# A change to a kernel

A Trainium2 kernel in raw Bass. Each change is traced through the code before it is run; then its result is given, and at the end why.

## The inputs

From the reference program:

~~~python
kernel_name = 'mk_seq_preln_d1_jaxref_r4_5c7816'
_drawn_inputs = setup_inputs
def setup_inputs(seed: int=0):
    np.random.seed(seed)
    _w = jnp.asarray
    def _L0_attn_setup():
        import jax, jax.numpy as jnp
        import numpy as np
        B, S, H = (2, 512, 512)
        NH, HD = (16, H // 16)
        WINDOW = 256
        THETA = 10000.0
        EPS = 1e-06
        def rmsnorm(x, w):
            var = jnp.mean(jnp.square(x), axis=-1, keepdims=True)
            return x * jax.lax.rsqrt(var + EPS) * w
        def rope(x, cos, sin):
            d2 = x.shape[-1] // 2
            x1, x2 = (x[..., :d2], x[..., d2:])
            c = cos[None, :, None, :]
            s = sin[None, :, None, :]
            return jnp.concatenate([x1 * c - x2 * s, x2 * c + x1 * s], axis=-1)
        key = jax.random.key(seed)
        k1, k2, k3 = jax.random.split(key, 3)
        sc = 1.0 / np.sqrt(H)
        return {'hidden_states': jax.random.normal(k1, (B, S, H), dtype=jnp.float32), 'Wqkv': jax.random.normal(k2, (H, 3 * H), dtype=jnp.float32) * sc, 'q_norm_w': jnp.ones((H,), dtype=jnp.float32), 'k_norm_w': jnp.ones((H,), dtype=jnp.float32), 'Wo': jax.random.normal(k3, (H, H), dtype=jnp.float32) * sc}
    _L0_attn_in = _L0_attn_setup()
    def _L0_ffn_setup():
        import jax, jax.numpy as jnp
        import numpy as np
        def ternary_quantize(t, threshold, scale):
            return jnp.where(t > threshold, scale, jnp.where(t < -threshold, -scale, 0.0)).astype(t.dtype)
        key = jax.random.key(seed)
        k1, k2, k3 = jax.random.split(key, 3)
        B, S, D = (4, 1024, 512)
        x = jax.random.normal(k1, (B, S, D), dtype=jnp.float32)
        weight = jax.random.normal(k2, (D, D), dtype=jnp.float32) * 0.02
        rram_variation = jax.random.normal(k3, (D, D), dtype=jnp.float32) * 0.05
        return {'x': x, 'weight': weight, 'rram_variation': rram_variation}
    _L0_ffn_in = _L0_ffn_setup()
    _d = {'L0_attn_hidden_states': _L0_attn_in['hidden_states'], 'L0_attn_Wqkv': _L0_attn_in['Wqkv'], 'L0_attn_q_norm_w': _L0_attn_in['q_norm_w'], 'L0_attn_k_norm_w': _L0_attn_in['k_norm_w'], 'L0_attn_Wo': _L0_attn_in['Wo'], 'L0_ffn_weight': _L0_ffn_in['weight'], 'L0_ffn_rram_variation': _L0_ffn_in['rram_variation']}
    _x0 = _d['L0_attn_hidden_states']
    _d['L0_attn_hidden_states'] = jax.random.normal(jax.random.fold_in(jax.random.key(seed), 1), (1, 2048, 512), dtype=_x0.dtype)
    del _x0
    return _d
def setup_inputs(seed=0):
    import zlib
    import numpy as np
    out = dict(_drawn_inputs(seed))
    spreads = {'L0_attn_q_norm_w': (1.0, 0.2), 'L0_attn_k_norm_w': (1.0, 0.2)}
    factors = {}
    for name, (base, spread) in spreads.items():
        noise = np.random.default_rng([zlib.crc32(name.encode()), seed]).standard_normal(out[name].shape)
        drawn = base * np.exp(spread * noise) if base else spread * noise
        out[name] = jnp.asarray(drawn.astype(out[name].dtype))
    for name, factor in factors.items():
        out[name] = (out[name] * factor).astype(out[name].dtype)
    return out
~~~

## The kernel

This version passes the check below. Parts that the changes do not touch are left out, as marked.

~~~python
from contextlib import ExitStack
import numpy as np
import concourse.bass as bass
from concourse import mybir
F32 = mybir.dt.float32
F32R = mybir.dt.float32r
BF16 = mybir.dt.bfloat16
U32 = mybir.dt.uint32
ALU = mybir.AluOpType
ACT = mybir.ActivationFunctionType
AX_X = mybir.AxisListType.X
P = 128
SEQ, DIM = 2048, 512
HEADS, HEAD_DIM = 16, 32
HALF = HEAD_DIM // 2
WINDOW = 256
TILES = SEQ // P
CHUNKS = DIM // P
GROUP = 512
GT = GROUP // P
GROUPS = SEQ // GROUP
PAIRS = TILES // 2
STEPS = HEADS * PAIRS
STACKED = 3 * HEAD_DIM
MAXROWS = 2
NSTACK = 3
ST_LAG = 10
PV_LAG = 11
# ... lines 29 to 36 left out
    def done(self, instruction):
        return instruction.then_inc(self.sem, 1)
    def wait(self, engine, i):
        if i >= 0:
            engine.wait_ge(self.sem, i + 1)
class Arrivals:
    def __init__(self, sem, parts=1):
        self.sem, self.parts = sem, parts
    def sent(self, instruction):
        return instruction.then_inc(self.sem, 16)
    def wait(self, engine, use):
        if use >= 0:
            engine.wait_ge(self.sem, 16 * self.parts * (use + 1))
def build(nc, x_d, wqkv_d, qkw_d, wo_d, wf_d, rram_d, cos_d, sin_d, ident_d, out_d):
    ctx = ExitStack()
    with ctx:
        def sb(name, shape, dt=F32):
            return ctx.enter_context(nc.sbuf_tensor(name, shape, dt))
        def steps(name):
            return Steps(ctx.enter_context(nc.semaphore(name)))
        def arrivals(name, parts=1):
            return Arrivals(ctx.enter_context(nc.semaphore(name)), parts)
        sum_scr = nc.dram_tensor("sum_scr", [2, HEADS, SEQ // 2], F32, kind="Internal").ap()
        rec_scr = nc.dram_tensor("rec_scr", [2, HEADS, SEQ // 2], F32, kind="Internal").ap()
        qk_scr = nc.dram_tensor("qk_scr", [2, HEADS, 3, HEAD_DIM, SEQ], F32, kind="Internal").ap()
# ... lines 62 to 64 left out
        wqk = region_w[:, 0:8192].rearrange("p (s k n) -> p s k n", s=2, k=CHUNKS)
# ... lines 66 to 72 left out
        region_t = sb("region_t", [P, 8192], F32R)
        x_t = [region_t[:, 4096 * i:4096 * (i + 1)].rearrange("p (s k t) -> p s k t", s=2, k=CHUNKS)
               for i in range(2)]
        wo = region_t[:, 0:4096].rearrange("p (s k n) -> p s k n", s=2, k=CHUNKS)
        wf = region_t[:, 4096:8192].rearrange("p (s k n) -> p s k n", s=2, k=CHUNKS)
        region_o = sb("region_o", [P, 8192])
        qk_raw = region_o[:, 0:4096].rearrange("p (k n) -> p k n", k=CHUNKS)
        v_raw = region_o[:, 4096:6144].rearrange("p (k n) -> p k n", k=CHUNKS)
        rope = region_o[:, 0:2048].rearrange("p (i t) -> p i t", i=4)
        unit = region_o[:, 2048:6144].rearrange("p (i t) -> p i t", i=8)
        square = region_o[:, 6144:7168].rearrange("p (i t) -> p i t", i=2)
        sqsum = region_o[:, 7168:8192].rearrange("p (i t) -> p i t", i=2)
        o_t = region_o[:, :].rearrange("p (c t) -> p c t", c=CHUNKS)
        v = sb("v", [P, TILES, DIM])
        region_m = sb("region_m", [P, 5120])
        x_in = region_m[:, 0:2048].rearrange("p (i n) -> p i n", i=GT)
# ... lines 89 to 91 left out
        o_stage = region_m[:, 3072:4096].rearrange("p (i t) -> p i t", i=2)
        x3 = region_m[:, 0:2048].rearrange("p (i n) -> p i n", i=4)
        x1 = region_m[:, 2048:4096].rearrange("p (i n) -> p i n", i=4)
        y3 = region_m[:, 4096:5120].rearrange("p (i n) -> p i n", i=2)
        normed = sb("normed", [P, 4, GROUP])
        out_stage = normed
        half_h = sb("half_h", [P, 4, GROUP], F32R)
        last_h = region_t[:, 0:2048].rearrange("p (i t) -> p i t", i=4)
        stage_w = sb("stage_w", [P, 2, 1024])
        rec_bc = sb("rec_bc", [P, SEQ])
        last_n = rec_bc[:, :].rearrange("p (i t) -> p i t", i=4)
        diag = sb("diag", [P, 2, GROUP])
        ident = sb("ident", [P, P])
        ident_bf = sb("ident_bf", [P, P], BF16)
        ones = sb("ones", [P, P])
        mask = sb("mask", [P, 2, P])
        qkw = sb("qkw", [P, 8])
        ln_bias = sb("ln_bias", [P, 2])
        stats = sb("stats", [P, GT, 6])
        mean_var = sb("mean_var", [P, GT, 2])
        dev = sb("dev", [P, GT])
        rstd = sb("rstd", [P, GT])
        rms_dev = sb("rms_dev", [P, 2, GT])
        rms_rec = sb("rms_rec", [P, 2, GT])
# ... lines 116 to 121 left out
        below = stage_w[:, 0, 0:DIM].bitcast(BF16).rearrange("p (i n) -> p i n", i=2)
        xq = stage_w[:, 1, 0:DIM].bitcast(BF16).rearrange("p (i n) -> p i n", i=2)
        psum = ctx.enter_context(nc.psum_tensor("psum", [P, 8, 512], F32))
        BANK_XT, BANK_SUMS, BANK_PAIR, BANK_RMS = 0, 1, 2, 6
        BANK_ST, BANK_O = 4, 6
# ... lines 127 to 134 stand in the diff
        a_half = [arrivals(f"a_half{i}", 3) for i in range(4)]
        w_high, w_low = steps("w_high"), steps("w_low")
        bn, aggr, ln_dev, ln_rstd, xhat = (steps(n) for n in ("bn", "aggr", "ln_dev", "ln_rstd", "xhat"))
        xtr, xt_high, xt_low = steps("xtr"), steps("xt_high"), steps("xt_low")
        qk_mm, v_mm, v_out = steps("qk_mm"), steps("v_mm"), steps("v_out")
# ... lines 140 to 142 left out
        a_stack = [[arrivals(f"a_stack{i}{half}", 3) for half in range(2)] for i in range(NSTACK)]
        a_ones = [arrivals(f"a_ones{i}") for i in range(NSTACK)]
        a_rows = [arrivals(f"a_rows{i}") for i in range(2)]
        a_stage = [arrivals(f"a_stage{i}", 3) for i in range(2)]
        a_sums, a_recs, a_bc = arrivals("a_sums"), arrivals("a_recs"), arrivals("a_bc", 4)
        a_wraw = [arrivals(f"a_wraw{i}") for i in range(2)]
        a_wraw2 = [arrivals(f"a_wraw2{i}", 2) for i in range(2)]
# ... lines 150 to 155 left out
        a_x3 = [arrivals(f"a_x3{i}") for i in range(4)]
        a_out = [arrivals(f"a_out{i}") for i in range(4)]
        o_high, o_low, wo_mm, x1_s = steps("o_high"), steps("o_low"), steps("wo_mm"), steps("x1_s")
# ... lines 159 to 165 left out
        def pair_free(engine, n):
# ... lines 167 to 169 left out
            if p < 4:
                roped.wait(engine, 4 * (4 * g + p) + 3)
# ... lines 172 to 182 stand in the diff
            return normed[:, n % 4, :].bitcast(F32R) if n < 8 * GROUPS - 4 else last_n[:, n % 4, :].bitcast(F32R)
        def buffer_free(engine, n):
            if n < 8 * GROUPS - 4:
                a_half[n % 4].wait(engine, n // 4 - 1)
        def low_wait(engine, n):
            if n in LOW_DVE:
                k_low.wait(engine, LOW_DVE.index(n))
# ... lines 190 to 195 left out
        LOW_DVE = [8 * GROUPS - 4, 8 * GROUPS - 3]
# ... lines 197 to 199 left out
        STAGED = {4 * c + 4 + PV_LAG: c for c in range(2 * HEADS)}
        after = {2 * c + half: 32 * c + 28 + PV_LAG + 6 * half for c in range(CHUNKS) for half in range(2)}
        LOAD_SUMS = {n + 2: u for u, n in after.items()}
        RECIP = {n + 5 + 2 * (u % 2): u for u, n in after.items()}
# ... lines 204 to 209 stand in the diff
        @block.sync
        def _(eng):
            def load_x(g):
                for i in range(GT):
                    a_x.sent(eng.dma_start(x_in[:, i, :], x_tiles[GT * g + i]))
            def load_wo(k):
                if k >= 2:
                    wo_low.wait(eng, k - 2)
                a_wraw[k % 2].sent(eng.dma_start(stage_w[:, k % 2, 0:DIM], wo_d[P * k:P * (k + 1), :]))
            def load_trig(g):
                cols = slice(GROUP * g, GROUP * (g + 1))
                a_trig[g % 2].sent(eng.dma_start(trig[:, g % 2, 0, :], cos_d[:, cols]))
                a_trig[g % 2].sent(eng.dma_start(trig[:, g % 2, 1, :], sin_d[:, cols]))
            def store_half(g, c):
                n = 8 * g + c
                qk, hg, half = c // 4, (c // 2) % 2, c % 2
                for s in range(3):
# ... lines 227 to 229 left out
                        low_wait(eng, n)
                    dst = qk_scr[qk, 8 * hg:8 * hg + 8, s, HALF * half:HALF * (half + 1),
# ... lines 232 to 244 stand in the diff
            a_zero.sent(eng.dma_start(ones_scr[MAXROWS:rest, :], rec_bc[0:rest - MAXROWS, :]))
            const_set.wait(eng, 3)
            a_zero.sent(eng.dma_start(ones_scr[0:MAXROWS, :].rearrange("r (b t) -> (r b) t", t=P),
                                      ones[0:MAXROWS * SEQ // P, :]))
            xhat.wait(eng, GT - 1)
            load_x(1)
            for k in range(2):
                load_wo(k)
            for g in range(GROUPS):
                if g + 1 < GROUPS:
                    roped.wait(eng, 16 * (g - 1) + 15)
                    load_trig(g + 1)
                if g:
                    for c in range(4, 8):
                        store_half(g - 1, c)
                if g + 2 < GROUPS:
                    xhat.wait(eng, GT * (g + 1) + 3)
                    load_x(g + 2)
                if g + 1 < GROUPS:
                    for c in range(4):
                        store_half(g, c)
            def load_stack(h, half):
                i = h % NSTACK
                cols = slice(half_from(h), SEQ) if half else slice(0, half_from(h))
# ... lines 269 to 271 left out
                else:
                    rows = P
                    a_zero.wait(eng, 0)
                    if i < 2:
                        qk_mm.wait(eng, 8 * GROUPS - 1)
                    else:
                        v_mm.wait(eng, TILES - 1)
                    if half == 0:
                        a_ones[i].sent(eng.dma_start(f32(k_stack[i][STACKED:P, :]), ones_scr))
# ... lines 281 to 285 left out
            for i in range(2):
                a_half[i].wait(eng, 2 * (GROUPS - 1) - 1)
# ... lines 288 to 290 left out
            for i in range(2):
                a_half[i].wait(eng, 2 * GROUPS - 1)
# ... lines 293 to 298 left out
            for s in range(LAST):
                if s in M_TR:
# ... lines 301 to 303 left out
                    dst = q_stack[h % NSTACK][STACKED:STACKED + MAXROWS, 1024 * half:1024 * (half + 1)]
                    a_rows[c % 2].sent(eng.dma_start(f32(dst), f32(max_rows[:, c % 2, :])))
                if s == 6:
                    load_stack(1, 1)
                if s in (8, 12):
                    load_stack(2, (8, 12).index(s))
                if s in (7, 9, 11, 13):
                    store_half(GROUPS - 1, {7: 6, 9: 7, 11: 2, 13: 3}[s])
                if s == 20:
                    for i in range(2, 4):
                        a_half[i].wait(eng, 2 * GROUPS - 1)
# ... lines 315 to 318 left out
                if s in STAGED:
                    c = STAGED[s]
                    h, half = divmod(c, 2)
# ... lines 322 to 334 stand in the diff
                    a_recs.wait(eng, u)
                    o_done.wait(eng, 2 * (u - 2) + 1)
                    for h in range(4):
                        a_bc.sent(eng.dma_start(
                            rec_bc[HEAD_DIM * h:HEAD_DIM * (h + 1), 1024 * half:1024 * (half + 1)],
                            rec_scr[half, 4 * c + h:4 * c + h + 1, :].to_broadcast([HEAD_DIM, SEQ // 2])))
                if s in LOAD_SUMS:
                    u = LOAD_SUMS[s]
                    c, half = divmod(u, 2)
                    a_stage[half].wait(eng, 4 * c + 3)
                    recd.wait(eng, u - 2)
                    a_sums.sent(eng.dma_start(sums[:, u % 2, :], sum_scr[half, 4 * c:4 * c + 4, :].rearrange(
                        "h (i t) -> (h i) t", t=32)))
                if s in RECIP:
                    u = RECIP[s]
                    c, half = divmod(u, 2)
# ... lines 351 to 361 stand in the diff
                if s + 8 in TERN:
                    k = TERN.index(s + 8)
# ... lines 364 to 367 left out
                    a_wraw2[k % 2].sent(eng.dma_start(stage_w[:, k % 2, 0:DIM], wf_d[P * k:P * (k + 1), :]))
                    a_wraw2[k % 2].sent(eng.dma_start(stage_w[:, k % 2, DIM:2 * DIM], rram_d[P * k:P * (k + 1), :]))
            for t in range(TILES):
                if t + 4 < TILES:
                    load_x3(t + 4)
                if t >= 3:
                    out_s.wait(eng, t - 3)
                    a_out[(t - 3) % 4].sent(eng.dma_start(out_tiles[t - 3], out_stage[:, (t - 3) % 4, :]))
            for t in range(TILES - 3, TILES):
                out_s.wait(eng, t)
                a_out[t % 4].sent(eng.dma_start(out_tiles[t], out_stage[:, t % 4, :]))
            for i in range(4):
                a_out[i].wait(eng, TILES // 4 - 1)
        @block.tensor
        def _(eng):
# ... lines 383 to 411 stand in the diff
                if g == 0:
                    wv_high.wait(eng, CHUNKS - 1)
                    wv_low.wait(eng, CHUNKS - 1)
                j = 0
                for k in range(CHUNKS):
                    for a, b in SPLIT:
                        last = nc.tensor.matmul(psum[:, BANK_PAIR + 2 * (n % 2) + e, :],
                                                x_t[g % 2][:, b, k, P * i:P * (i + 1)],
                                                wv[:, a, k, :], start=(j == 0), stop=(j == 11))
                        j += 1
                v_mm.done(last)
            def sum_squares(g, s):
                sq_added.wait(eng, 6 * g + 3 * s + 2)
                r_dev.wait(eng, 2 * g + s - 1)
                for i in range(GT):
                    last = nc.tensor.matmul(psum[:, BANK_SUMS, i:i + 1], sqsum[:, s, P * i:P * (i + 1)],
                                            ones[:, 0:1], start=True, stop=True)
                sq_mm.done(last)
            def spread_rms(g, s):
                diag_s.wait(eng, GT * (2 * g + s) + GT - 1)
                if g:
                    scaled.wait(eng, 8 * (g - 1) + 4 * s + 3)
                rms_mm.done(nc.tensor.matmul(psum[:, BANK_RMS + s, :], ones[:, :], diag[:, s, :],
                                             start=True, stop=True))
            a_const.wait(eng, 0)
# ... lines 437 to 439 left out
            for g in range(GROUPS):
                xt_high.wait(eng, GT * g + 3)
                xt_low.wait(eng, GT * g + 3)
# ... lines 443 to 456 left out
            def scores(n):
# ... lines 458 to 465 left out
                elif n == 0:
                    r_dev.wait(eng, 2 * GROUPS - 1)
                    xt_low.wait(eng, TILES - 1)
# ... lines 469 to 471 left out
                for e in range(2):
                    qt = 2 * j + e
                    k0 = max(0, qt - 2)
                    last = nc.tensor.matmul(psum[:, 2 * (n % 2) + e, P * (k0 - qt + 2):3 * P],
# ... lines 476 to 486 left out
            def scores_t(n):
# ... lines 488 to 493 left out
                for e in range(2):
# ... lines 495 to 497 left out
                    last = nc.tensor.matmul(psum[:, BANK_ST + e, 0:P * (q1 - kt)],
# ... lines 499 to 501 left out
            def times_v(n):
# ... lines 503 to 505 left out
                if n % 4 == 0:
                    staged.wait(eng, c - 2)
                    if n == 0:
                        scaled.wait(eng, 8 * GROUPS - 1)
                cols = slice(P * (n % 4), P * (n % 4 + 1))
                for b in range(3):
                    for e in range(2):
# ... lines 513 to 517 left out
                        for r, w in ((2 * e, v[:, kt, HEAD_DIM * h:HEAD_DIM * (h + 1)]),
                                     (2 * e + 1, ones[:, 0:HEAD_DIM])):
                            last = nc.tensor.matmul(psum[32 * r:32 * r + 32, BANK_O + c % 2, cols], w, probs,
# ... lines 521 to 523 left out
            for s in range(STEPS + PV_LAG):
                if 0 <= s - ST_LAG < STEPS:
                    scores_t(s - ST_LAG)
                if s < STEPS:
                    scores(s)
                else:
                    if s - 2 < STEPS:
# ... lines 531 to 533 left out
                if s in W_TR:
                    k, d0 = transpose_w(W_TR[s])
                    for e in range(2):
                        last = nc.tensor.transpose(psum[:, 2 * (s % 2) + e, 3 * P:4 * P],
                                                   w_fold[:, k % 2, P * (d0 + e):P * (d0 + e + 1)], ident[:, :])
                    w_tr.done(last)
                if 0 <= s - PV_LAG < STEPS:
                    times_v(s - PV_LAG)
            def project_o(t, chunks):
                g, i = divmod(t, GT)
                if chunks[0] == 0:
                    if t >= 4:
                        x1_s.wait(eng, t - 4)
                    elif t == 0:
                        wo_high.wait(eng, CHUNKS - 1)
# ... lines 549 to 556 stand in the diff
                                                start=(c == 0 and a + b == 0), stop=(c == CHUNKS - 1 and a == 1))
                if chunks[-1] == CHUNKS - 1:
                    wo_mm.done(last)
            def transpose_xq(t):
# ... lines 561 to 564 left out
                for c in range(CHUNKS):
                    last = nc.tensor.transpose(psum[:, BANK_XQ + t % 2, 0:DIM // 2].bitcast(BF16)[:, P * c:P * (c + 1)],
                                               xq[:, t % 2, P * c:P * (c + 1)], ident_bf[:, :])
                xq_tr.done(last)
            def ffn(t):
# ... lines 570 to 574 left out
                else:
                    expd.wait(eng, 2 * STEPS - 1)
                j = 0
                for c in range(CHUNKS):
                    for a in range(2):
                        last = nc.tensor.matmul(psum[:, BANK_FFN + t % 2, :], xq_t[t % 2][:, c, :], wf[:, a, c, :],
                                                start=(j == 0), stop=(j == 7))
                        j += 1
                ffn_mm.done(last)
            m_row.wait(eng, 2 * HEADS - 1)
            for t in range(GT):
                project_o(t, range(CHUNKS - 1))
            for t in range(TILES + 3):
                if t < TILES:
                    project_o(t, range(CHUNKS - 1 if t < GT else 0, CHUNKS))
# ... lines 590 to 594 left out
        def _(eng):
            const_set.wait(eng, 3)
            def ln_sqrt(g):
                aggr.wait(eng, GT * g + 3)
                ln_rstd.wait(eng, g - 1)
                ln_dev.done(nc.scalar.activation(dev[:, :], mean_var[:, :, 1], ACT.Sqrt, bias=ln_bias[:, 0:1]))
            def high_x(t):
                xtr.wait(eng, t)
                g, i = divmod(t, GT)
# ... lines 604 to 610 stand in the diff
                    qk_mm.wait(eng, 8 * g + c)
                    m = 4 * g + p - 1
                    if m >= 0:
                        sq_added.wait(eng, 3 * (m // 2) + (0 if m % 2 == 0 else 2))
                    squared.done(nc.scalar.activation(square[:, half, :],
                                                      psum[:, BANK_PAIR + 2 * ((6 * g + p) % 2) + half, :],
                                                      ACT.Square))
            def rms_sqrt(g, s):
# ... lines 619 to 622 left out
                r_dev.done(nc.scalar.activation(rms_dev[:, s, :], psum[:, BANK_SUMS, 0:GT], ACT.Sqrt,
                                                bias=ln_bias[:, 1:2], scale=1.0 / DIM))
            def evacuate_v(g, p, e):
                t = GT * g + 2 * p + e
                v_mm.wait(eng, t)
                v_out.done(nc.scalar.copy(v[:, t, :], psum[:, BANK_PAIR + 2 * ((6 * g + 4 + p) % 2) + e, :]))
            def high_qk(g, c):
                n = 8 * g + c
                scaled.wait(eng, n)
# ... lines 632 to 642 stand in the diff
                for p in range(4):
                    squares(g, p)
                    if p == 2:
                        rms_sqrt(g, 0)
                    if g + 1 < GROUPS:
                        high_x(GT * (g + 1) + p)
# ... lines 649 to 657 stand in the diff
                    high_qk(g, 2 * e)
                    high_qk(g, 2 * e + 1)
                rms_sqrt(g, 1)
                for e in range(2):
                    evacuate_v(g, 1, e)
                    if g + 1 == GROUPS:
                        high_qk(g, 4 + 2 * e)
                        high_qk(g, 5 + 2 * e)
            def exponentials(n):
                h, j = head_pair(n)
                pv.wait(eng, n - 3)
                if n == 0:
                    xtr.wait(eng, TILES - 1)
                    roped.wait(eng, 16 * GROUPS - 1)
                for e in range(2):
                    st.wait(eng, 2 * n + e)
                    cols = P * min(3, TILES - 2 * j - e)
                    expd.done(nc.scalar.activation(prob[:, n % NPT, e, 0:cols], psum[:, BANK_ST + e, 0:cols],
                                                   ACT.Exp, scale=SCALE))
            def stage(c):
                pv.wait(eng, 4 * c + 3)
                if c >= 2:
                    a_stage[c % 2].wait(eng, c // 2 - 1)
                staged.done(nc.scalar.copy(o_stage[:, c % 2, :], psum[:, BANK_O + c % 2, :]))
            def high_o(g, chunks):
                for c in chunks:
                    o_done.wait(eng, GROUPS * c + g)
                    if g < 2 and c == 0:
                        st.wait(eng, TILES * (HEADS - 2 + g) - 1)
                    if g >= 2:
                        wo_mm.wait(eng, GT * (g - 2) + 3)
                    o_high.done(nc.scalar.copy(o_split[g % 2][:, 0, c, :], o_t[:, c, GROUP * g:GROUP * (g + 1)]))
            for s in range(STEPS + PV_LAG + 2):
                if 0 <= s - ST_LAG < STEPS:
# ... lines 692 to 694 left out
                if s in EARLY_O:
                    high_o(0, [EARLY_O.index(s)])
                if s in WO_S:
                    k = WO_S.index(s)
                    if k == 0:
                        for i in range(4):
# ... lines 701 to 710 stand in the diff
                    dev3.done(nc.scalar.activation(dev[:, t % 4:t % 4 + 1], mean_var[:, t % 4, 1:2], ACT.Sqrt,
                                                   bias=ln_bias[:, 0:1]))
                if 0 <= t - 2 < TILES:
# ... lines 714 to 716 left out
                    xq_out.done(nc.scalar.copy(
                        xq_t[u % 2][:, :, :],
                        psum[:, BANK_XQ + u % 2, 0:DIM // 2].bitcast(BF16).rearrange("p (c t) -> p c t", c=CHUNKS)))
        @block.gpsimd
        def _(eng):
# ... lines 722 to 758 left out
            for g in range(GROUPS):
# ... lines 760 to 765 left out
                for c in range(4):
                    low_qk(g, c)
# ... lines 768 to 774 stand in the diff
                if n + ST_LAG - 2 in EARLY_O:
                    low_o(0, EARLY_O.index(n + ST_LAG - 2))
# ... lines 777 to 781 left out
                if j < PAIRS - 1:
                    far = prob[:, n % NPT, :, 2 * P:3 * P]
# ... lines 784 to 793 stand in the diff
            def ln_stats(g):
                for i in range(GT):
                    a_x.wait(eng, g)
                    xhat.wait(eng, GT * (g - 1) + i)
                    bn.done(vec.bn_stats(stats[:, i, :], x_in[:, i, :]))
                for i in range(GT):
                    bn.wait(eng, GT * g + i)
                    aggr.done(vec.bn_aggr(mean_var[:, i, :], stats[:, i, :]))
            def ln_recip(g):
                ln_dev.wait(eng, g)
                ln_rstd.done(vec.reciprocal(rstd[:, :], dev[:, :]))
            def normalise(t):
                g, i = divmod(t, GT)
                ln_rstd.wait(eng, g)
                xtr.wait(eng, t - 2)
                xhat.done(vec.tensor_scalar(x_hat[:, t % 2, :], x_in[:, i, :], mean_var[:, i, 0:1],
                                            rstd[:, i:i + 1], ALU.subtract, ALU.mult))
            def low_x(t):
# ... lines 812 to 818 stand in the diff
                banks = BANK_PAIR + 2 * ((6 * g + p) % 2)
                squared.wait(eng, 8 * g + 2 * p + 1)
                a_trig[g % 2].wait(eng, g // 2)
                for i, (half, s) in enumerate(((0, 0), (1, 1), (1, 0), (0, 1))):
                    if m:
                        rotated.wait(eng, 2 * (m - 1) + i // 2)
                    roped.done(vec.scalar_tensor_tensor(rope[:, i, :], psum[:, banks + half, :],
                                                        qkw[:, 2 * p + half:2 * p + half + 1],
                                                        trig[:, g % 2, s, :], ALU.mult, ALU.mult))
            def rms_recip(g, s):
                m = 2 * g + s
                r_dev.wait(eng, m)
                r_rec.done(vec.reciprocal(rms_rec[:, s, :], rms_dev[:, s, :]))
# ... lines 832 to 834 left out
                for i in range(GT):
                    diag_s.done(vec.tensor_scalar(diag[:, s, P * i:P * (i + 1)], ident[:, :],
                                                  rms_rec[:, s, i:i + 1], None, ALU.mult))
            def scale_qk(g, c):
# ... lines 839 to 842 left out
                scaled.done(vec.tensor_tensor(f32(low_buffer(n)), unit[:, c, :], psum[:, BANK_RMS + s, :],
                                              ALU.mult))
            def low_w(k):
                for i, (raw, kept) in enumerate(w_halves(k)):
                    w_high.wait(eng, 2 * k + i)
                    w_low.done(vec.tensor_tensor(kept(1), raw, f32(kept(0)), ALU.subtract))
            a_const.wait(eng, 0)
            ident_cast.done(vec.tensor_copy(ident_bf[:, :], ident[:, :]))
            ln_stats(0)
# ... lines 852 to 862 stand in the diff
                if more:
                    ln_stats(g + 1)
                    ln_recip(g + 1)
                    normalise(t)
                    normalise(t + 1)
                for p in range(4):
                    rope_products(g, p)
                    if more:
                        low_x(t + p)
                        if p < 2:
                            normalise(t + 2 + p)
# ... lines 874 to 880 stand in the diff
                                                          ALU.subtract))
                    if p == 2:
# ... lines 883 to 886 left out
            def fill(h):
                if h == 0:
                    r_dev.wait(eng, 2 * GROUPS - 1)
                else:
                    maxed.wait(eng, PAIRS * h - 2)
                filled.done(vec.memset(psum[:, 0:2, 0:P], LOWEST))
            def merge(n):
# ... lines 894 to 898 left out
                merged.done(vec.copy_predicated(psum[:, 2 * (n % 2):2 * (n % 2) + 2, 0:P], mask[:, :, :].bitcast(U32),
                                                psum[:, 2 * (n % 2):2 * (n % 2) + 2, 2 * P:3 * P]))
# ... lines 901 to 913 left out
            def split_maxima(c):
# ... lines 915 to 918 left out
                cols = neg_max[:, h % 2, PAIRS * half:PAIRS * (half + 1)]
# ... lines 920 to 940 left out
            def split_wf(i, s):
                k, d0 = i // 2, 2 * (i % 2)
                w_tr.wait(eng, i)
                for e in range(2):
                    src = psum[:, 2 * (s % 2) + e, 3 * P:4 * P]
# ... lines 946 to 954 left out
            def divide(i):
                c, g = divmod(i, GROUPS)
                cols = slice(GROUP * g, GROUP * (g + 1))
# ... lines 958 to 1064 left out
~~~

## The check

Each version is built for the chip and then run in the instruction-level simulator with its race detector on. The run must end, and the outputs must be finite and agree with the reference within bounds. A version can fail by a data race, a semaphore race, a deadlock, NaN or inf, wrong values, a read of memory that it has not written, or a refusal by the build. The simulator fills memory that was never written with NaN and refuses most reads of bytes that still belong to an earlier tile. The race detector takes semaphore waits and drains, with what follows from them, as order. Queue order serves between TensorE's matmuls and transposes, except in the row-tile case below; on another engine it does not order a compute instruction's write after an earlier compute instruction's read, whatever the distance. It also counts as data races, when nothing orders them, two engines on one PSUM bank and 32-partition quadrant, reads included; two matmuls from different row tiles of one tiling mode into one bank and quadrant; and two Pool instructions in which different Q7 cores both read or both write the same 16 partitions, the cores being counted from each operand's start partition. A wait on an engine's compute instruction covers its earlier compute instructions. Most reads of SBUF or PSUM bytes last written under another tensor's name are refused, padding included.

## Change 1, to the kernel above

~~~diff
--- before.py
+++ after.py
@@ -127,8 +127,9 @@
         BANK_WO, BANK_XQ, BANK_FFN = 0, 6, 4
         zero_set, a_zero = steps("zero_set"), arrivals("a_zero", 3)
         const_set, mask_set, ident_cast = steps("const_set"), steps("mask_set"), steps("ident_cast")
-        a_const = arrivals("a_const", 2)
-        a_w = [[arrivals(f"a_w{part}{k}") for k in range(CHUNKS)] for part in range(2)]
+        a_const = arrivals("a_const")
+        a_wqk = [arrivals(f"a_wqk{p}") for p in range(4)]
+        a_wv = arrivals("a_wv")
         wv_high, wv_low = steps("wv_high"), steps("wv_low")
         a_x = arrivals("a_x", GT)
         a_trig = [arrivals(f"a_trig{i}", 2) for i in range(2)]
@@ -172,11 +173,14 @@
                 squared.wait(engine, 8 * g + 2 * p + 1)
             else:
                 v_out.wait(engine, 4 * g + 2 * (p - 4) + 1)
-        def w_halves(k):
+        def w_halves(p):
             for half in range(2):
-                yield (qk_raw[:, k, :].rearrange("c (g h x f) -> c x g h f", g=4, x=2, f=HALF)[:, half],
-                       lambda s, half=half: wqk[:, s, k, :].rearrange(
-                           "c (g x h f) -> c x g h f", g=4, x=2, f=HALF)[:, half])
+                yield (qk_raw[:, :, 256 * p:256 * (p + 1)].rearrange(
+                           "c k (h x f) -> c x k h f", x=2, f=HALF)[:, half],
+                       lambda s, half=half: wqk[:, s, :, 256 * p + P * half:256 * p + P * (half + 1)].rearrange(
+                           "c k (h f) -> c k h f", f=HALF))
+        def xt_bank(t):
+            return (BANK_XT, BANK_RMS, BANK_RMS + 1, BANK_SUMS)[t] if t < GT else BANK_XT
         def high_buffer(n):
             return half_h[:, n % 4, :] if n < 8 * GROUPS - 4 else last_h[:, n % 4, :]
         def low_buffer(n):
@@ -204,6 +208,8 @@
         SPREAD = {n + 7 + 2 * (u % 2): u for u, n in after.items()}
         DIVIDE = {n + 11 + 2 * (u % 2) + q: 2 * u + q for u, n in after.items() for q in range(2)}
         EARLY_O = [STEPS - 3, STEPS + 1, STEPS + 5]
+        SPLIT_O = [(0, 0), (0, 1), (0, 2), (1, 0), (1, 1), (1, 2), (0, 3), (1, 3)] + [
+            (g, c) for g in (2, 3) for c in range(CHUNKS)]
         LAST = STEPS + 32
         WO_S = [16, 20, 24, 28]
         block = ctx.enter_context(nc.Block())
@@ -232,13 +238,14 @@
                                  GROUP * g:GROUP * (g + 1)]
                     a_half[n % 4].sent(eng.dma_start(dst, f32(high_buffer(n) if high else low_buffer(n))))
             load_x(0)
-            for dst, src in ((ident, ident_d), (qkw, qkw_d)):
-                a_const.sent(eng.dma_start(dst[:, :], src))
-            for k in range(CHUNKS):
-                a_w[0][k].sent(eng.dma_start(qk_raw[:, k, :], wqkv_d[P * k:P * (k + 1), 0:2 * DIM]))
+            a_const.sent(eng.dma_start(ident[:, :], ident_d))
+            w_rows = wqkv_d.rearrange("(k p) n -> p k n", p=P)
+            for p in range(4):
+                cols = slice(256 * p, 256 * (p + 1))
+                a_wqk[p].sent(eng.dma_start(qk_raw[:, :, cols], w_rows[:, :, cols]))
+            a_const.sent(eng.dma_start(qkw[:, :], qkw_d))
             load_trig(0)
-            for k in range(CHUNKS):
-                a_w[1][k].sent(eng.dma_start(v_raw[:, k, :], wqkv_d[P * k:P * (k + 1), 2 * DIM:3 * DIM]))
+            a_wv.sent(eng.dma_start(v_raw, w_rows[:, :, 2 * DIM:3 * DIM]))
             zero_set.wait(eng, 0)
             rest = P - STACKED
             a_zero.sent(eng.dma_start(zero_scr, rec_bc[0:rest, :]))
@@ -322,13 +329,13 @@
                     staged.wait(eng, c)
                     tokens = slice(1024 * half, 1024 * (half + 1))
                     rows = HEAD_DIM * (h % 4)
+                    dst = sum_scr[half, h, :].rearrange("(j e t) -> e j t", e=2, t=P)
+                    src = o_stage[HEAD_DIM:HEAD_DIM + 65:64, c % 2, :].rearrange("p (j t) -> p j t", t=P)
+                    a_stage[c % 2].sent(eng.dma_start(dst, src))
                     for e in range(2):
                         dst = o_t[rows:rows + HEAD_DIM, h // 4, tokens].rearrange("p (j e t) -> p e j t", e=2, t=P)
                         src = o_stage[64 * e:64 * e + HEAD_DIM, c % 2, :].rearrange("p (j t) -> p j t", t=P)
                         a_stage[c % 2].sent(eng.dma_start(dst[:, e], src))
-                    dst = sum_scr[half, h, :].rearrange("(j e t) -> e j t", e=2, t=P)
-                    src = o_stage[HEAD_DIM:HEAD_DIM + 65:64, c % 2, :].rearrange("p (j t) -> p j t", t=P)
-                    a_stage[c % 2].sent(eng.dma_start(dst, src))
                 if s in SPREAD:
                     u = SPREAD[s]
                     c, half = divmod(u, 2)
@@ -351,11 +358,11 @@
                     recd.wait(eng, u)
                     a_recs.sent(eng.dma_start(rec_scr[half, 4 * c:4 * c + 4, :].rearrange("h (i t) -> (h i) t", t=32),
                                               recs[:, u % 2, :]))
-                if s == STEPS + PV_LAG + 1:
+                if s in (STEPS + PV_LAG + 1, STEPS + PV_LAG + 3):
                     expd.wait(eng, 2 * STEPS - 1)
                     selected.wait(eng, 2 * STEPS - HEADS - 1)
                     pv.wait(eng, STEPS - 1)
-                    for t in range(4):
+                    for t in ((0, 1) if s == STEPS + PV_LAG + 1 else (2, 3)):
                         load_x3(t)
                 if s + 6 in WO_S[2:]:
                     load_wo(WO_S.index(s + 6))
@@ -383,29 +390,27 @@
             SPLIT = ((0, 0), (0, 1), (1, 0))
             def transpose_x(t):
                 xhat.wait(eng, t)
-                xt_high.wait(eng, t - 1)
-                xt_low.wait(eng, t - 1)
+                if t >= GT:
+                    xt_high.wait(eng, t - 1)
+                    xt_low.wait(eng, t - 1)
                 for k in range(CHUNKS):
-                    last = nc.tensor.transpose(psum[:, BANK_XT, P * k:P * (k + 1)],
+                    last = nc.tensor.transpose(psum[:, xt_bank(t), P * k:P * (k + 1)],
                                                x_hat[:, t % 2, P * k:P * (k + 1)], ident[:, :])
                 xtr.done(last)
             def project_qk(g, p):
                 n = 6 * g + p
                 pair_free(eng, n)
-                order = [(half, k) for half in range(2) for k in range(CHUNKS)]
-                if n == 0:
-                    order = [(half, k) for k in range(CHUNKS) for half in range(2)]
-                for half, k in order:
-                    if n == 0 and half == 0:
-                        w_high.wait(eng, 2 * k + 1)
-                        w_low.wait(eng, 2 * k + 1)
-                    for a, b in SPLIT:
-                        w = wqk[:, a, k, 256 * p + P * half:256 * p + P * (half + 1)]
-                        last = nc.tensor.matmul(psum[:, BANK_PAIR + 2 * (n % 2) + half, :], w,
-                                                x_t[g % 2][:, b, k, :], start=(k == 0 and a + b == 0),
-                                                stop=(k == CHUNKS - 1 and a == 1))
-                    if k == CHUNKS - 1:
-                        qk_mm.done(last)
+                for half in range(2):
+                    if g == 0:
+                        w_high.wait(eng, 2 * p + half)
+                        w_low.wait(eng, 2 * p + half)
+                    for k in range(CHUNKS):
+                        for a, b in SPLIT:
+                            w = wqk[:, a, k, 256 * p + P * half:256 * p + P * (half + 1)]
+                            last = nc.tensor.matmul(psum[:, BANK_PAIR + 2 * (n % 2) + half, :], w,
+                                                    x_t[g % 2][:, b, k, :], start=(k == 0 and a + b == 0),
+                                                    stop=(k == CHUNKS - 1 and a == 1))
+                    qk_mm.done(last)
             def project_v(g, p, e):
                 n, i = 6 * g + 4 + p, 2 * p + e
                 pair_free(eng, n)
@@ -549,8 +554,8 @@
                         wo_low.wait(eng, CHUNKS - 1)
                         maxed.wait(eng, STEPS - 1)
                 for c in chunks:
-                    o_high.wait(eng, CHUNKS * g + c)
-                    o_low.wait(eng, CHUNKS * g + c)
+                    o_high.wait(eng, SPLIT_O.index((g, c)))
+                    o_low.wait(eng, SPLIT_O.index((g, c)))
                     for a, b in SPLIT:
                         last = nc.tensor.matmul(psum[:, BANK_WO + t % 4, :],
                                                 o_split[g % 2][:, a, c, P * i:P * (i + 1)], wo[:, b, c, :],
@@ -604,7 +609,7 @@
                 if g >= 2:
                     v_mm.wait(eng, GT * (g - 2) + 3)
                 xt_high.done(nc.scalar.copy(x_t[g % 2][:, 0, :, P * i:P * (i + 1)],
-                                            psum[:, BANK_XT, :].rearrange("p (k t) -> p k t", k=CHUNKS)))
+                                            psum[:, xt_bank(t), :].rearrange("p (k t) -> p k t", k=CHUNKS)))
             def squares(g, p):
                 for half in range(2):
                     c = 2 * p + half
@@ -632,11 +637,14 @@
                 buffer_free(eng, n)
                 q_high.done(nc.scalar.copy(high_buffer(n), f32(low_buffer(n))))
             ln_sqrt(0)
-            for k in range(CHUNKS):
-                high_x(k)
-                a_w[0][k].wait(eng, 0)
-                for raw, kept in w_halves(k):
+            def high_w(p):
+                a_wqk[p].wait(eng, 0)
+                for raw, kept in w_halves(p):
                     w_high.done(nc.scalar.copy(kept(0), raw))
+            high_w(0)
+            for t in range(GT):
+                high_x(t)
+            high_w(1)
             for g in range(GROUPS):
                 if g + 1 < GROUPS:
                     ln_sqrt(g + 1)
@@ -649,9 +657,11 @@
                     if p < 2 and g:
                         high_qk(g - 1, 4 + 2 * p)
                         high_qk(g - 1, 5 + 2 * p)
-                    if p == 1 and g == 0:
+                    if p < 2 and g == 0:
+                        high_w(2 + p)
+                    if p == 2 and g == 0:
+                        a_wv.wait(eng, 0)
                         for k in range(CHUNKS):
-                            a_w[1][k].wait(eng, 0)
                             wv_high.done(nc.scalar.copy(wv[:, 0, k, :], v_raw[:, k, :]))
                 for e in range(2):
                     evacuate_v(g, 0, e)
@@ -701,10 +711,12 @@
                             a_half[i].wait(eng, 2 * GROUPS - 1)
                     a_wraw[k % 2].wait(eng, k // 2)
                     wo_high.done(nc.scalar.copy(wo[:, 0, k, :], stage_w[:, k % 2, 0:DIM]))
+            high_o(1, range(CHUNKS - 1))
             high_o(0, [CHUNKS - 1])
+            high_o(1, [CHUNKS - 1])
             for t in range(TILES + 2):
                 if t < TILES:
-                    if t % GT == 1 and t // GT + 1 < GROUPS:
+                    if t % GT == 1 and 1 < t // GT + 1 < GROUPS:
                         high_o(t // GT + 1, range(CHUNKS))
                     aggr3.wait(eng, t)
                     rstd3.wait(eng, t - 4)
@@ -768,7 +780,7 @@
             for c in range(4, 8):
                 low_qk(GROUPS - 1, c)
             def low_o(g, c):
-                o_high.wait(eng, CHUNKS * g + c)
+                o_high.wait(eng, SPLIT_O.index((g, c)))
                 o_low.done(nc.gpsimd.tensor_tensor(o_split[g % 2][:, 1, c, :], o_t[:, c, GROUP * g:GROUP * (g + 1)],
                                                    f32(o_split[g % 2][:, 0, c, :]), ALU.subtract))
             for n in range(STEPS):
@@ -784,10 +796,8 @@
                     selected.done(nc.gpsimd.affine_select(out=far, in_=far, compare_op=ALU.is_ge, fill=0.0,
                                                           base=WINDOW - 1 - 2 * P, pattern=[[0, 2], [-1, P]],
                                                           channel_multiplier=1))
-            low_o(0, CHUNKS - 1)
-            for g in range(1, GROUPS):
-                for c in range(CHUNKS):
-                    low_o(g, c)
+            for g, c in SPLIT_O[CHUNKS - 1:]:
+                low_o(g, c)
         @block.vector
         def _(eng):
             vec = nc.vector
@@ -812,7 +822,7 @@
                 g, i = divmod(t, GT)
                 xt_high.wait(eng, t)
                 xt_low.done(vec.tensor_tensor(x_t[g % 2][:, 1, :, P * i:P * (i + 1)],
-                                              psum[:, BANK_XT, :].rearrange("p (k t) -> p k t", k=CHUNKS),
+                                              psum[:, xt_bank(t), :].rearrange("p (k t) -> p k t", k=CHUNKS),
                                               f32(x_t[g % 2][:, 0, :, P * i:P * (i + 1)]), ALU.subtract))
             def rope_products(g, p):
                 m = 4 * g + p
@@ -852,11 +862,12 @@
             ln_recip(0)
             normalise(0)
             normalise(1)
-            for k in range(CHUNKS):
-                low_x(k)
-                if k < 2:
-                    normalise(2 + k)
-                low_w(k)
+            low_w(0)
+            for t in range(GT):
+                low_x(t)
+                if t < 2:
+                    normalise(2 + t)
+            low_w(1)
             for g in range(GROUPS):
                 more = g + 1 < GROUPS
                 t = GT * (g + 1)
@@ -874,7 +885,9 @@
                     if p < 2 and g:
                         scale_qk(g - 1, 4 + 2 * p)
                         scale_qk(g - 1, 5 + 2 * p)
-                    if p == 1 and g == 0:
+                    if p < 2 and g == 0:
+                        low_w(2 + p)
+                    if p == 2 and g == 0:
                         for k in range(CHUNKS):
                             wv_high.wait(eng, k)
                             wv_low.done(vec.tensor_tensor(wv[:, 1, k, :], v_raw[:, k, :], f32(wv[:, 0, k, :]),
~~~

### Trace

1. The hunks, in order.
 - Semaphores: `a_const` goes from 2 parts to 1; the per-k `a_w` semaphores become `a_wqk[0..3]` and `a_wv`.
 - `w_halves` now takes p, a 256-column block over all four k. `xt_bank(t)` gives banks 0, 6, 7, 1 for t = 0..3, then 0.
 - `SPLIT_O` lists the order of output splits.
 - Sync: ident, four qk column loads, qkw, trig, one v load; the sums DMA moves ahead of the two o DMAs; load_x3 is split over two steps.
 - Tensor: no xt waits for t < 4; `project_qk` waits per half when g == 0; `project_o` waits by `SPLIT_O`.
 - Scalar: high_w(0), four high_x, high_w(1), then high_w(2), high_w(3) and the v split inside the g = 0 loop; high_o is reordered.
 - Pool: low_o follows `SPLIT_O`. Vector: low_w is moved like high_w, and the v split moves from p = 1 to p = 2.

2. Shapes of `w_halves`. The raw view is [128, 4, 8, 16] with steps 1024, 32, 1. The kept view is [128, 4, 8, 16] at column 256p + 128·half + 16h + f. The old mapping was 256g + 128x + 16h + f, so it is the same layout. Each operand still has three free dims.

3. Transpose banks. Do t = 0..3 overwrite something unread? They use four distinct banks. t = 4 returns to bank 0 behind `xt_high.wait(eng, t - 1)` and `xt_low.wait(eng, t - 1)`, both at value 4. Banks 1, 6 and 7 are next written by sum_squares and spread_rms, which come after group 0's first projections, themselves behind `xt_low.wait(eng, GT * g + 3)`. x_hat reuse keeps `xtr.wait(eng, t - 2)`. This part is ordered.

4. `a_const`. `sent` adds 16 per DMA. Two DMAs still use this semaphore: `a_const.sent(eng.dma_start(ident[:, :], ident_d))` and `a_const.sent(eng.dma_start(qkw[:, :], qkw_d))`. The total is 32. With one part, `a_const.wait(eng, 0)` waits for 16·1·1 = 16, where it used to wait for 32. Is the second send ordered after any wait on the first? Between the two stand only four a_wqk DMA issues on sync, with no wait. Both transfers can therefore be in flight together.

5. The Trainium skill's page on DMA says that the 16 engines each post their own increment, and that when two DMAs in flight share a semaphore, the later one's early completions can fill the count. So ≥16 can be met by 10 increments of ident and 6 of qkw. Issuing ident first gives no completion order, as that page also states. This wait stands on tensor and on vector at the start, both printed. It is a wait that different increments can meet. The parts count of 2 had closed it.

6. Who then orders the read of qkw? `rope_products` reads `qkw[:, 2 * p + half:2 * p + half + 1]` after `squared` and `a_trig` waits. a_trig counts other DMAs, issued on sync after the qkw load. No printed wait reaches 32 on a_const, so any order for the vector read has to follow from other waits.

7. Raw weight bytes. `qk_raw = region_o[:, 0:4096]`, `rope = region_o[:, 0:2048]`, `unit = region_o[:, 2048:6144]`. rope covers all columns of k = 0 and 1. Does rope_products(0, 0) run before block 2 is split? Vector order at p = 0: rope_products(0, 0), low_x(4), normalise(6), low_w(2). rope is thus written first, and low_w(2) then reads rope products as raw weights for k = 0, 1.

8. Scalar at p = 0: squares(0, 0), high_x(4), high_w(2). Vector's rope write waits `squared` at 2 only, and high_w(2) comes after those squares, so scalar reads qk_raw columns 512:768 while vector writes the same bytes. This is a certain data race, and the values of blocks 2 and 3 would be damaged as well. The old code had split all four k before the loop.

9. low_w(1) against rope_products(0, 0), both on vector: project_qk(0, 0) waits for `w_low` 0 and 1 only, so squared(1) does not imply that block 1 was read. Queue order on vector does not order a write after an earlier read, so this is another gap.

10. The v split at p = 2 reads 4096:6144, which unit[4..7] shares. The unit writers for p = 2 are in left-out lines, so this is not decided here.

11. Deadlock? project_qk(0, 2) needs w_low at 5 and 6, from low_w(2), which needs high_w(2) after high_x(4). Transpose 4 needs xhat(4), issued before vector's loop. The tensor loop itself is left out, but no cycle shows in the printed lines.

12. Output splits. Scalar issues (0,0..2) early, then (1,0..2), (0,3), (1,3), then groups 2 and 3. This equals `SPLIT_O`, and `1 < t // GT + 1` skips group 1. Pool takes `SPLIT_O[3:]` in the same order. Indices agree.

13. The sums DMA reorder: a_stage still receives 3 × 16 before its waits at 48. No new fault.

14. Ranking. Two faults are plain: the shared a_const semaphore, which tensor and vector wait on before any transpose or projection, and the overlap of qk_raw with rope, reached only after the first projection and squares. The first comes earliest in the run and does not depend on values, so a semaphore race on a_const is forecast, with a data race on region_o as the next candidate.

Verdict before the run: it fails with a semaphore race (chance of passing: 2 in 100).

### Result

The version failed with a semaphore race.

~~~text
SemaphoreRace: DVE (I-6761) waits for semaphore $105 a_const >= 16, which can be met by SP (I-56) (incremented it to 16) and also by SP (I-61) (incremented it to 32): on hardware the wait may pass after either.
~~~

## Trying a fix

Steps 4 to 6 found the reported race: DVE I-6761 waits for `a_const` >= 16, which SP I-56 or SP I-61 can meet. This repair uses separate counts for `ident` and `qkw`. Steps 7 to 10 find overwritten raw weights, mended here by earlier splits and a wait on `w_low`.

~~~diff
--- before.py
+++ after.py
@@ -128,5 +128,5 @@
         zero_set, a_zero = steps("zero_set"), arrivals("a_zero", 3)
         const_set, mask_set, ident_cast = steps("const_set"), steps("mask_set"), steps("ident_cast")
-        a_const = arrivals("a_const")
+        a_const, a_qkw = arrivals("a_const"), arrivals("a_qkw")
         a_wqk = [arrivals(f"a_wqk{p}") for p in range(4)]
         a_wv = arrivals("a_wv")
@@ -244,5 +244,5 @@
                 cols = slice(256 * p, 256 * (p + 1))
                 a_wqk[p].sent(eng.dma_start(qk_raw[:, :, cols], w_rows[:, :, cols]))
-            a_const.sent(eng.dma_start(qkw[:, :], qkw_d))
+            a_qkw.sent(eng.dma_start(qkw[:, :], qkw_d))
             load_trig(0)
             a_wv.sent(eng.dma_start(v_raw, w_rows[:, :, 2 * DIM:3 * DIM]))
@@ -645,5 +645,6 @@
             for t in range(GT):
                 high_x(t)
-            high_w(1)
+            for p in range(1, 4):
+                high_w(p)
             for g in range(GROUPS):
                 if g + 1 < GROUPS:
@@ -658,7 +659,5 @@
                         high_qk(g - 1, 4 + 2 * p)
                         high_qk(g - 1, 5 + 2 * p)
-                    if p < 2 and g == 0:
-                        high_w(2 + p)
-                    if p == 2 and g == 0:
+                    if p == 1 and g == 0:
                         a_wv.wait(eng, 0)
                         for k in range(CHUNKS):
@@ -828,4 +827,7 @@
                 m = 4 * g + p
                 banks = BANK_PAIR + 2 * ((6 * g + p) % 2)
+                if m == 0:
+                    a_qkw.wait(eng, 0)
+                    w_low.wait(eng, 7)
                 squared.wait(eng, 8 * g + 2 * p + 1)
                 a_trig[g % 2].wait(eng, g // 2)
@@ -868,5 +870,6 @@
                 if t < 2:
                     normalise(2 + t)
-            low_w(1)
+            for p in range(1, 4):
+                low_w(p)
             for g in range(GROUPS):
                 more = g + 1 < GROUPS
@@ -886,7 +889,5 @@
                         scale_qk(g - 1, 4 + 2 * p)
                         scale_qk(g - 1, 5 + 2 * p)
-                    if p < 2 and g == 0:
-                        low_w(2 + p)
-                    if p == 2 and g == 0:
+                    if p == 1 and g == 0:
                         for k in range(CHUNKS):
                             wv_high.wait(eng, k)
~~~

`a_const` now counts only `ident`, and `a_qkw` orders the load of `qkw` before its first read. All raw query and key weights are split before `rope` is written, and the wait for eight `w_low` increments also covers the scalar reads. The value split returns to p = 1, before `unit[4]` is likely written. Column loads and per-half projection waits stay. One semaphore is added; no wait cycle shows. Left-out waits and the reordered tail remain the main risk. Chance of passing: 82 in 100.

The patched version passed the check.

The run confirms that separate counts and the earlier splits suffice; it was not on a chip, and no run tested one hunk alone. The patch cures the fault, but gives up splitting blocks 2 and 3 inside the loop and the values at p = 2. "Steps 7 to 10 find overwritten raw weights" is too wide: step 10 decides nothing, and `bn.wait` in `ln_stats(1)` closes step 9, so `w_low.wait(eng, 7)` adds nothing needed. `unit[4]` was a guess at left-out lines.

## Why change 1 failed

A wait for at least a count is sound only if no increment that it did not count can take the place of one that it did. An increment ordered neither after the wait nor after the counted ones can do so. Before the change, the part count of 2 made the wait ask for both loads in full.

A chip could be harmed: the Trainium skill's page on DMA states that two DMAs in flight on one semaphore can fill each other's count, so `ident` could be read partly landed.

The trace in hindsight. The forecast was right. Steps 4 and 5 decided it. The message confirms the vector wait; it does not name the tensor wait.

Step 9 is false in "so this is another gap": `ln_stats(1)` stands between `low_w(1)` and the first rope write on vector, and its `bn.wait(eng, GT * g + i)` covers the earlier `low_w(1)`.

Steps 7 and 8, rope over weight block 2, hold by the printed lines, but no run reported them. The patched version splits all four blocks before the loop. The `qkw` read of step 6 now has its own wait on `a_qkw`. Step 10 rested on left-out lines and no run decides it. In step 11, "issued before vector's loop" holds only of the loop over p: `normalise(t)` with t = 4 stands inside the loop over g, after `ln_stats(g + 1)`.

To carry over. When a change edits the expected count of a DMA semaphore, recount every send on it: a wait below the total of DMAs in flight together can be met by the wrong one, and each loaded buffer needs a wait that covers its own load.
